# A change to a kernel

A Trainium2 kernel in Tile. Each change is traced through the code before it is run; then its result is given, and at the end why.

## The inputs

From the reference program:

~~~python
kernel_name = 'mk_cond_seq_d2_seqx_r4_2eda0f'
~~~

The reference program's inputs, by name, type and shape:

~~~text
x: float32 [128, 64, 256]
itok_B_0_2: int32 [128]
itok_B_0_15: int32 [128]
L0_cond_w1_nr: float32 [256, 256]
L0_cond_b1_nr: float32 [256]
L0_cond_w2_nr: float32 [256, 256]
L0_cond_b2_nr: float32 [256]
L0_cond_w1_tsr: float32 [256, 256]
L0_cond_b1_tsr: float32 [256]
L0_cond_w2_tsr: float32 [256, 256]
L0_cond_b2_tsr: float32 [256]
L0_cond_w1_sr: float32 [256, 512]
L0_cond_b1_sr: float32 [512]
L0_cond_w2_sr: float32 [512, 256]
L0_cond_b2_sr: float32 [256]
L0_cond_w3_sr: float32 [256, 256]
L0_cond_b3_sr: float32 [256]
L0_cond_gamma: float32 [256]
L0_cond_beta: float32 [256]
L1_cond_down_W: float32 [64, 256]
L1_cond_down_b: float32 [64]
L1_cond_up_W: float32 [256, 64]
L1_cond_up_b: float32 [256]
L1_cond_expert_W: float32 [16, 64, 64]
L1_cond_expert_b: float32 [16, 64]
L1_cond_domain_emb: float32 [16, 64]
L1_cond_ln_gamma: float32 [256]
L1_cond_ln_beta: float32 [256]
~~~

## The kernel

This version passes the check below.

~~~python
from contextlib import ExitStack
import numpy as np
import concourse.bass as bass
import concourse.bacc as bacc
import concourse.tile as tile
from concourse import mybir
from concourse.bass_utils import run_bass_kernel_spmd
F32 = mybir.dt.float32
F16 = mybir.dt.float16
I32 = mybir.dt.int32
U8 = mybir.dt.uint8
AF = mybir.ActivationFunctionType
ALU = mybir.AluOpType
AX = mybir.AxisListType
ET = mybir.EngineType
PSUM = bass.MemoryType.PSUM
P = 128
B, S, H, A, E = 128, 64, 256, 64, 16
SC = 64.0
EPS = 1e-5
NE = E + 2
LEAD = 5
NMAX = {"S": 32, "N": 34, "T": 32}
BASE = {"S": 0, "N": 32, "T": 66}
NT = 98
SLOTS = 4 * NT
FAR = 1000.0
BIG = 8192.0
YD = H + A
AHEAD = 3
LAST = 100
XBYTES = P * 2 * S * 4
UBYTES = P * 2 * H * 2
XMAX = (B - 1) * XBYTES
UMAX = (NE - 1) * UBYTES
class Pack:
    def __init__(self, **parts):
        self.at, n = {}, 0
        for k, a in parts.items():
            self.at[k] = (n, a.shape[1:])
            n += int(np.prod(a.shape[1:]))
        self.array = np.ascontiguousarray(
            np.concatenate([a.reshape(a.shape[0], -1) for a in parts.values()], axis=1)
        )
    def view(self, t, k):
        n, shape = self.at[k]
        v = t[:, n : n + int(np.prod(shape))]
        if len(shape) == 2:
            v = v.rearrange("p (a b) -> p a b", a=shape[0])
        return v
def layout(x, itok_B_0_2, itok_B_0_15, **w):
    f = lambda a: np.ascontiguousarray(np.asarray(a))
    w = {k.replace("L0_cond_", "").replace("L1_cond_", ""): f(v) for k, v in w.items()}
    two = lambda a: f(a.reshape(-1, P, a.shape[1]).transpose(1, 0, 2))
    col = lambda a: f(a.reshape(-1, P).T)
    rep = lambda a, n=P: f(np.broadcast_to(a.reshape(1, -1), (n, a.size)))
    r = np.arange(P, dtype=np.float32)
    packs = {
        "ids": Pack(cls=f(itok_B_0_2).reshape(B, 1), dom=f(itok_B_0_15).reshape(B, 1)),
        "pc": Pack(tri=(r[:, None] < r[None, :]).astype(np.float32), bid=r[:, None],
                   ident=np.eye(P, dtype=np.float32)),
        "pd": Pack(dwT=two(w["down_W"].T), gamc=col(w["gamma"]), betc=col(w["beta"]),
                   dwb=np.tile(w["down_b"], 2).reshape(P, 1), b1s=col(w["b1_sr"]), b2s=col(w["b2_sr"]),
                   b1n=col(w["b1_nr"]), b1t=col(w["b1_tsr"]), bos=col(w["b3_sr"]), bon=col(w["b2_nr"]),
                   bot=col(w["b2_tsr"])),
        "w1s": Pack(w=two(w["w1_sr"])),
        "wos": Pack(wo=two(w["w3_sr"]), woT=two(w["w3_sr"].T)),
        "w2s": Pack(w=two(w["w2_sr"])),
        "wn": Pack(w1=two(w["w1_nr"]), wo=two(w["w2_nr"]), woT=two(w["w2_nr"].T)),
        "wt": Pack(w1=two(w["w1_tsr"]), wo=two(w["w2_tsr"]), woT=two(w["w2_tsr"].T)),
        "rows": Pack(gam=rep(w["gamma"], 1), lng=rep(w["ln_gamma"], 1), lnb=rep(w["ln_beta"], 1)),
        "brow": Pack(n=rep(w["b2_nr"], 1), t=rep(w["b2_tsr"], 1), upb=rep(w["up_b"], 1), beta=rep(w["beta"], 1)),
        "ex": Pack(w=f(np.concatenate([w["expert_W"]] * 2, axis=1).transpose(1, 0, 2))),
        "eb": Pack(b=f(w["expert_b"].T), emb=f(w["domain_emb"].T)),
        "upT": Pack(w=f(np.concatenate([w["up_W"].T, w["up_W"].T], axis=0))),
    }
    arrays = {"xT": f(f(x).reshape(B, S, 2, P).transpose(0, 3, 2, 1)).reshape(B, P, 2 * S)}
    arrays.update({k: p.array for k, p in packs.items()})
    return arrays, packs
class Builder:
    def __init__(self, tc, nc, d, packs, out):
        self.tc, self.nc, self.d, self.packs, self.out = tc, nc, d, packs, out
    def sb(self, name, shape, dt=F32):
        return self.sp.tile(shape, dt, name=name)
    def load(self, name, eng=None, dt=F32, rows=None):
        src = self.d[name]
        n = rows or src.shape[0]
        t = self.sb("i_" + name, [n, src.shape[1]], dt)
        (eng or self.nc.sync).dma_start(t, src.to_broadcast([n, src.shape[1]]) if rows else src)
        pack = self.packs[name]
        return {k: pack.view(t, k) for k in pack.at}
    def build(self):
        tc = self.tc
        with ExitStack() as es:
            es.enter_context(tc.manual_schedule())
            self.sp = es.enter_context(tc.tile_pool(name="sp", bufs=1))
            self.pp = es.enter_context(tc.tile_pool(name="pp", bufs=1, space=PSUM))
            self.y = [self.pp.tile([P, 2, 512], F32, name=f"y{i}") for i in range(2)]
            self.hid = [self.pp.tile([P, 512], F32, name=f"hid{i}") for i in range(2)]
            self.pdTb = self.pp.tile([P, 4, P], F32, name="pdT")
            self.pdT = self.pdTb[:, 0]
            self.pup = self.pp.tile([P, 2, H], F32, name="pup")
            dp = es.enter_context(tc.tile_pool(name="dp", bufs=1, space=bass.MemoryType.DRAM))
            self.utd = dp.tile([NE, P, 2 * H], F16, name="utd")
            self.buffers()
            self.prologue()
            self.cascade()
    def buffers(self):
        t2 = lambda n, s, dt=F32: [self.sb(f"{n}{i}", s, dt) for i in range(2)]
        self.xr = [self.sb(f"xr{i}", [P, 4, 2 * S]) for i in range(AHEAD + 1)]
        self.xfirst = {(c, p): self.sb(f"xf{c}{p}", [P, 4, 2 * S]) for c in "NT" for p in range(AHEAD)}
        self.xh1, self.xl1 = t2("xh", [P, 2, 258], F16), t2("xl", [P, 2, 258], F16)
        self.xh, self.xl = ([t[:, :, 0:256] for t in ts] for ts in (self.xh1, self.xl1))
        self.g, self.gh, self.gl = t2("g", [P, 2, 256]), t2("gh", [P, 2, 256], F16), t2("gl", [P, 2, 256], F16)
        self.s1g = self.sb("s1g", [P, 4, 256])
        self.s1h, self.s1l = self.sb("s1h", [P, 4, 256], F16), self.sb("s1l", [P, 4, 256], F16)
        self.st = t2("st", [P, 12])
        self.v, self.rs, self.nm1 = t2("v", [P, 4]), t2("rs", [P, 4]), t2("nm1", [P, 2])
        self.ds = t2("ds", [P, 2, A])
        self.zt = t2("zt", [P, 2, H])
        self.hg, self.t1, self.t2 = t2("hg", [P, P]), t2("t1", [P, 2, P], F16), t2("t2", [P, 2, P], F16)
        self.u = t2("u", [P, 4, 2 * H], F16)
        self.y2, self.o = t2("y2", [P, 2, H]), t2("o", [P, 2, H])
        self.idx = {c: self.sb("idx" + c, [P, LEAD], I32) for c in "SNT"}
        self.lu = {c: self.sb("lu" + c, [1, 4], I32) for c in "SNT"}
        self.lf = self.sb("lf", [P, 1], F16)
    def split(self, src, hi, lo, scale=SC, dve=False):
        nc = self.nc
        if dve:
            nc.vector.tensor_scalar(hi, src, scale, None, ALU.mult)
        else:
            nc.scalar.activation(hi, src, AF.Copy, scale=scale)
        nc.vector.scalar_tensor_tensor(lo, src, scale, hi, ALU.mult, ALU.subtract)
    def split_pool(self, src, wide, hi, lo):
        nc = self.nc
        nc.scalar.activation(wide, src, AF.Copy, scale=SC)
        nc.scalar.activation(hi, src, AF.Copy, scale=SC)
        nc.gpsimd.tensor_tensor(lo, wide, hi, ALU.subtract)
    def prologue(self):
        nc, sb = self.nc, self.sb
        V = nc.vector
        ids = self.load("ids", dt=I32)
        pc = self.load("pc", eng=nc.scalar)
        exw = self.load("ex")["w"]
        upT = self.upT = self.load("upT", eng=nc.scalar)["w"]
        pd = self.pd = self.load("pd", eng=nc.scalar)
        w1s = self.load("w1s", eng=nc.scalar)["w"]
        w2s = self.load("w2s", eng=nc.scalar)["w"]
        self.ident, self.bid, self.tri = pc["ident"], pc["bid"], pc["tri"]
        rowS = sb("rowS", [P, 128])
        nc.gpsimd.iota(rowS, [[1, 128]], base=-int(FAR), channel_multiplier=0, allow_small_or_imprecise_dtypes=True)
        self.mhalf = sb("mhalf", [P, 4])
        nc.gpsimd.memset(self.mhalf, -0.5)
        warm = sb("warm", [P, 4])
        nc.scalar.activation(warm, self.mhalf, AF.Gelu)
        self.ut = sb("ut", [P, NE, 2 * H], F16)
        nc.gpsimd.memset(self.ut[A:P, :, H : 2 * H], 0.0)
        row = sb("row", [P, SLOTS])
        nc.gpsimd.iota(row, [[1, SLOTS]], base=0, channel_multiplier=0, allow_small_or_imprecise_dtypes=True)
        ones = sb("ones", [P, P])
        nc.gpsimd.memset(ones, 1.0)
        avg = sb("avg", [P, P])
        nc.gpsimd.memset(avg, 1.0 / H)
        base = sb("base", [P, 4])
        nc.gpsimd.memset(base[:, 0:1], 0.0)
        nc.gpsimd.memset(base[:, 1:2], 4.0 * BASE["N"])
        nc.gpsimd.memset(base[:, 2:3], 4.0 * BASE["T"])
        for i in range(2):
            nc.gpsimd.memset(self.t1[i][A:P], 1.0)
        self.W = {}
        for c in "NT":
            self.W[c + "b"] = sb("bias" + c, [P, YD], F16)
            nc.gpsimd.memset(self.W[c + "b"], 0.0)
        self.one16 = sb("one16", [P, P], F16)
        nc.gpsimd.memset(self.one16, 1.0)
        m = sb("m", [P, 4])
        V.tensor_scalar(m[:, 0:1], ids["cls"], 2, None, ALU.is_equal)
        bid16 = sb("bid16", [P, 1], F16)
        V.tensor_copy(bid16, self.bid)
        pr, pr2 = self.hid
        nc.tensor.matmul(pr[:, 0:1], self.tri, m[:, 0:1], start=True, stop=True)
        dS = sb("dS", [P, 1])
        V.scalar_tensor_tensor(dS, m[:, 0:1], -FAR, pr[:, 0:1], ALU.mult, ALU.add)
        oh = sb("oh", [P, SLOTS], F16)
        V.tensor_scalar(oh[:, 0:128], rowS, dS, None, ALU.is_equal)
        nc.tensor.matmul(pr2[0:1, 0:128], bid16, oh[:, 0:128], start=True, stop=True)
        self.tx = sb("tx", [1, 128], I32)
        V.tensor_scalar(self.tx, pr2[0:1, 0:128], float(XBYTES), None, ALU.mult)
        for p in range(AHEAD):
            self.fetch_x("S", p, self.values(self.tx[:, 4 * p : 4 * p + 4], XMAX))
            if p == 0:
                self.late_wos = self.load("wos")
        self.eb = self.load("eb")
        self.brow = self.load("brow", rows=33)
        rk, ms = sb("rk", [P, 8]), sb("ms", [P, 1])
        ti, ti2 = sb("ti", [P, 4], I32), sb("ti2", [P, 4], I32)
        tf = self.tf = sb("tf", [P, 4])
        cnt = sb("cnt", [P, 3])
        cnti = self.cnti = sb("cnti", [P, 6], I32)
        dest, ev = sb("dest", [P, 1]), sb("ev", [P, 4])
        ev16 = sb("ev16", [P, 1], F16)
        dg = sb("dg", [P, 2, A])
        dgc = self.dgc = sb("dgc", [P, 2, A])
        pdt = self.pdT
        b32 = sb("b32", [P, P], F16)
        self.idh, self.idl = sb("idh", [P, 2, P + A], F16), sb("idl", [P, 2, A], F16)
        def ranks():
            nc.tensor.matmul(pr[:, 0:4], self.tri, m, start=True, stop=True)
            nc.tensor.matmul(pr[:, 4:8], ones, m, start=True, stop=True)
        def average():
            for k in range(2):
                nc.tensor.matmul(pdt[:, 0:A], avg, dg[:, k], start=(k == 0), stop=(k == 1))
        ts, tt = V.tensor_scalar, V.tensor_tensor
        steps = [
            lambda: ts(m[:, 1:2], ids["cls"], 0, None, ALU.is_equal),
            lambda: ts(m[:, 2:3], ids["cls"], 1, None, ALU.is_equal),
            lambda: ts(ev[:, 0:1], ids["dom"], -1.0, float(E), ALU.max, ALU.min),
            lambda: V.tensor_reduce(ms, m[:, 0:3], AX.X, ALU.add),
            lambda: ts(ev[:, 1:2], ev[:, 0:1], -1.0, E + 1.0, ALU.is_equal, ALU.mult),
            lambda: ts(m[:, 3:4], ms, -1.0, 1.0, ALU.mult, ALU.add),
            ranks,
            lambda: ts(ev[:, 2:3], ev[:, 0:1], float(E), None, ALU.is_equal),
            lambda: ts(b32, self.bid.to_broadcast([P, P]), 32.0, -BIG, ALU.mult, ALU.add),
            lambda: tt(ev[:, 3:4], ev[:, 1:2], ev[:, 2:3], ALU.add),
            lambda: V.tensor_copy(rk, pr[:, 0:8]),
            lambda: tt(ev16, ev[:, 3:4], ev[:, 0:1], ALU.add),
            lambda: ts(ti, rk[:, 4:8], 3.0, None, ALU.add),
            lambda: tt(base[:, 0:3], base[:, 0:3], rk[:, 0:3], ALU.add),
            lambda: ts(ti2, ti, 2, None, ALU.arith_shift_right),
        ]
        steps2 = [
            lambda: V.tensor_copy(tf, ti2),
            lambda: ts(dg[:, 0], pd["dwT"][:, 0], pd["gamc"][:, 0:1], None, ALU.mult),
            lambda: ts(base[:, 3:4], tf[:, 1:2], 4.0, 4.0 * BASE["N"], ALU.mult, ALU.add),
            lambda: (ts(dg[:, 1], pd["dwT"][:, 1], pd["gamc"][:, 1:2], None, ALU.mult), average()),
            lambda: tt(base[:, 3:4], base[:, 3:4], rk[:, 3:4], ALU.add),
            lambda: V.tensor_copy(cnt, tf[:, 0:3]),
            lambda: tt(base, base, m, ALU.mult),
            lambda: tt(cnt[:, 1:2], tf[:, 1:2], tf[:, 3:4], ALU.add),
            lambda: V.tensor_reduce(dest, base, AX.X, ALU.add),
            lambda: ts(cnti[:, 0:3], cnt, float(LEAD), None, ALU.max),
            lambda: ts(oh, row, dest, None, ALU.is_equal),
            lambda: ts(cnti[:, 3:6], cnti[:, 0:3], 1, None, ALU.bitwise_and),
        ]
        for f in steps:
            f()
        ew = self.ew = sb("ew", [P, E, A], F16)
        nc.scalar.activation(ew, exw, AF.Copy, scale=SC)
        V.scalar_tensor_tensor(ew[A:P], exw[A:P], SC, ew[A:P], ALU.mult, ALU.subtract)
        self.uh, self.ul = sb("uh", [P, H], F16), sb("ul", [P, H], F16)
        self.split(upT, self.uh, self.ul)
        w1h, w1l = sb("w1sh", [P, 2, 2 * H], F16), sb("w1sl", [P, 2, 2 * H], F16)
        for k in range(2):
            self.split(w1s[:, k], w1h[:, k], w1l[:, k])
        self.W["S1"] = (w1h, w1l)
        self.b1 = sb("b1", [P, 4])
        bh, bl = self.xh1[0][:, :, 256], self.xl1[0][:, :, 256]
        V.tensor_copy(bh, pd["bos"])
        tt(bl, pd["bos"], bh, ALU.subtract)
        w2h, w2l = sb("w2sh", [P, 4, H], F16), sb("w2sl", [P, 4, H], F16)
        wide = sb("wide", [P, 4, H])
        self.expert_products(range(0, 3))
        for i in range(2):
            sl = slice(2 * i, 2 * i + 2)
            self.split_pool(w2s[:, sl], wide[:, sl], w2h[:, sl], w2l[:, sl])
            if i == 0:
                self.xsplit("S", 0)
        self.W["S2"] = (w2h, w2l)
        for f in steps2:
            f()
        nc.gpsimd.tensor_scalar(self.idh[:, 0, 0:P], self.ident, SC, None, ALU.mult)
        nc.gpsimd.tensor_scalar(self.idh[:, 1, A : A + P], self.ident, SC, None, ALU.mult)
        self.expert_splits(0)
        for k in range(2):
            tt(dgc[:, k], dg[:, k], pdt[:, 0:A], ALU.subtract)
        self.dest_ready = (row, oh, ev16, b32, bid16)
        self.expert_splits(1)
    def tables(self):
        nc, sb, V = self.nc, self.sb, self.nc.vector
        row, oh, ev16, b32, bid16 = self.dest_ready
        p1, p2 = self.pup.rearrange("p a b -> p (a b)"), self.pdTb.rearrange("p a b -> p (a b)")[:, 0:SLOTS]
        nc.tensor.matmul(p2[0:1], bid16, oh, start=True, stop=True)
        nc.tensor.matmul(p1[0:1, 0:SLOTS], ev16, oh, start=True, stop=True)
        self.tab = sb("tab", [1, NT + 1, 8], I32)
        nc.gpsimd.memset(self.tab[:, NT - AHEAD :, 0:4], 0)
        nc.gpsimd.memset(self.tab[:, 0, 4:8], 0)
        for o, ps, bytes_ in (
            (self.tab[:, 0 : NT - AHEAD, 0:4], p2[0:1, 4 * AHEAD :], XBYTES),
            (self.tab[:, 1:, 4:8], p1[0:1, 0:SLOTS], UBYTES),
        ):
            V.tensor_scalar(o, ps.rearrange("o (t j) -> o t j", j=4), float(bytes_), None, ALU.mult)
    def store_rows(self):
        nc, sb, V = self.nc, self.sb, self.nc.vector
        p1 = self.pdTb.rearrange("p a b -> p (a b)")
        r = sb("r32", [P, 1])
        for j in range(4):
            nc.gpsimd.iota(r[32 * j : 32 * j + 32], [[0, 1]], base=int(BIG), channel_multiplier=1,
                           allow_small_or_imprecise_dtypes=True)
        self.sidx = sb("sidx", [P, NT], I32)
        for j in range(4):
            s = slice(32 * j, 32 * j + 32)
            V.tensor_scalar(self.sidx[s], p1[s, 0:SLOTS].rearrange("p (t j) -> p t j", j=4)[:, :, j], r[s], None, ALU.add)
    def prep(self, c, w):
        self.split_first(c, w["w1"])
        self.out_products(c, w["woT"])
        self.out_weights(c, w["wo"])
    def out_products(self, c, woT):
        nc = self.nc
        pup = self.pup.rearrange("p a b -> p (a b)")
        for m in range(2):
            for k in range(2):
                nc.tensor.matmul(
                    pup[:, m * A : (m + 1) * A], woT[:, k, m * P : (m + 1) * P], self.dgc[:, k],
                    start=(k == 0), stop=(k == 1),
                )
        if c != "s":
            for k in range(2):
                nc.tensor.matmul(
                    pup[0:33, P : P + A], self.pd["bo" + c][:, k : k + 1].to_broadcast([P, 33]), self.dgc[:, k],
                    start=(k == 0), stop=(k == 1),
                )
    def out_weights(self, c, wo):
        sb, V = self.sb, self.nc.vector
        pup = self.pup.rearrange("p a b -> p (a b)")
        wd, br = sb(f"wd{c}", [P, 2, A]), sb(f"br{c}", [33, YD])
        V.tensor_copy(wd, pup[:, 0 : 2 * A].rearrange("p (m a) -> p m a", m=2))
        if c != "s":
            V.tensor_copy(br[:, P : P + A], pup[0:33, P : P + A])
        h, l = sb(f"wo{c}h", [P, 2, YD], F16), sb(f"wo{c}l", [P, 2, YD], F16)
        for s, o in ((slice(0, P), slice(0, P)), (slice(P, H), slice(P + A, YD))):
            self.split(wo[:, :, s], h[:, :, o], l[:, :, o], dve=True)
        self.split(wd, h[:, :, P : P + A], l[:, :, P : P + A], dve=True)
        self.W[c.upper() + "o"] = (h, l)
        if c == "s":
            return
        for s, o in ((slice(0, P), slice(0, P)), (slice(P, H), slice(P + A, YD))):
            V.tensor_copy(br[:, o], self.brow[c][:, s])
        bh, bl = sb(f"bh{c}", [33, YD], F16), sb(f"bl{c}", [33, YD], F16)
        self.split(br, bh, bl, dve=True)
        bias = self.W[c.upper() + "b"]
        V.tensor_copy(bias[0:1], bh[0:1])
        V.tensor_copy(bias[32:33], bl[32:33])
    def split_first(self, c, w):
        h, l = self.sb(f"w1{c}h", [P, 2, H], F16), self.sb(f"w1{c}l", [P, 2, H], F16)
        self.split(w, h, l)
        self.W[c.upper() + "1"] = (h, l)
    def factors(self):
        nc, V, row = self.nc, self.nc.vector, self.dest_ready[0]
        nn = NMAX["N"]
        nf = self.sb("nf", [P, nn])
        V.tensor_scalar(nf, row[:, 0:nn], self.tf[:, 1:2], None, ALU.is_lt)
        self.bn, self.nf16 = self.sb("bn", [P, 2, nn]), self.sb("nf16", [P, nn], F16)
        for k in range(2):
            V.tensor_scalar(self.bn[:, k], nf, self.pd["b1n"][:, k : k + 1], None, ALU.mult)
        V.tensor_copy(self.nf16, nf)
        self.sn = self.sb("sn", [P, nn])
        V.tensor_scalar(self.sn, nf, 1.0 / SC, None, ALU.mult)
    def expert_ps(self, i):
        t, b = ((0, 0), (1, 0), (0, 1), (1, 1), (0, 0), (1, 0), (1, 1), (1, 0))[i]
        return self.y[t][:, b].rearrange("p (e f) -> p e f", e=2)
    def expert_products(self, todo):
        nc, ew = self.nc, self.ew
        for i in todo:
            for j in range(2):
                w = ew[:, 2 * i + j]
                o = self.expert_ps(i)[:, j]
                for h in (0, A):
                    nc.tensor.matmul(o[h : h + A], w, self.uh, start=True, stop=False, tile_position=(0, h))
                for h in (0, A):
                    nc.tensor.matmul(o[h : h + A], w[0:A], self.ul[0:A], start=False, stop=True, tile_position=(0, h))
    def expert_splits(self, i):
        nc, ut = self.nc, self.ut
        s = slice(2 * i, 2 * i + 2)
        if i < E // 2:
            src, scale = self.expert_ps(i), 1.0 / SC
        else:
            src, scale = self.upT.unsqueeze(1).to_broadcast([P, 2, H]), SC
        nc.scalar.activation(ut[:, s, 0:H], src, AF.Copy, scale=scale)
        nc.vector.scalar_tensor_tensor(
            ut[0:A, s, H : 2 * H], src[0:A], scale, ut[0:A, s, 0:H], ALU.mult, ALU.subtract)
    def bias_operands(self):
        sb, V = self.sb, self.nc.vector
        self.bt, self.ub, self.dw2 = sb("bt", [A, NE]), sb("ub", [NE, H]), sb("dw2", [P, 2, 2, A])
        exb, emb = self.eb["b"], self.eb["emb"]
        V.tensor_tensor(self.bt[:, 0:E], exb, emb, ALU.add)
        V.tensor_copy(self.bt[:, E : E + 1], emb[:, 0:1])
        V.tensor_copy(self.bt[:, E + 1 : NE], emb[:, E - 1 : E])
        V.tensor_tensor(self.ub, self.brow["upb"][0:NE], self.brow["beta"][0:NE], ALU.add)
        for j in range(2):
            V.tensor_copy(self.dw2[:, :, j], self.pd["dwT"])
    def bias_products(self):
        nc = self.nc
        row, oh, ev16, b32, bid16 = self.dest_ready
        nc.tensor.matmul(self.pdTb.rearrange("p a b -> p (a b)")[:, 0:SLOTS], b32, oh, start=True, stop=True)
        nc.tensor.matmul(self.pup[0:NE, 0], self.bt, self.upT[0:A], start=True, stop=True)
        for k in range(2):
            nc.tensor.matmul(
                self.pup[:, 1, 0:1], self.dw2[:, k].rearrange("p a b -> p (a b)"), self.pd["betc"][:, k : k + 1],
                start=(k == 0), stop=(k == 1),
            )
    def biases(self):
        nc, sb, V, ut = self.nc, self.sb, self.nc.vector, self.ut
        self.db, bb = sb("db", [P, 1]), sb("bb", [NE, H])
        bbh, bbl = sb("bbh", [NE, H], F16), sb("bbl", [NE, H], F16)
        V.tensor_tensor(bb, self.pup[0:NE, 0], self.ub, ALU.add)
        V.tensor_tensor(self.db, self.pup[:, 1, 0:1], self.pd["dwb"], ALU.add)
        self.split(bb, bbh, bbl, dve=True)
        self.bb = bbh, bbl
    def read_counts(self):
        _, v = self.nc.values_load_multi_w_load_instructions(
            self.cnti[0:1, 0:6], min_val=0, max_val=max(NMAX.values()),
            skip_runtime_bounds_check_because="tile counts of at most 34",
        )
        self.counts = {
            c: self.nc.s_assert_within(n, LEAD, NMAX[c], skip_runtime_bounds_check_because="at least LEAD, see above")
            for c, n in zip("SNT", v[0:3])
        }
        self.odd = dict(zip("SNT", v[3:6]))
    def values(self, ap, hi, eng=ET.SP):
        _, v = self.nc.values_load_multi_w_load_instructions(
            ap, engines=[eng], min_val=0, max_val=hi,
            skip_runtime_bounds_check_because="batch numbers and expert rows worked out above",
        )
        return v
    def xbuf(self, c, p):
        return self.xfirst.get((c, p), self.xr[p % (AHEAD + 1)])
    def fetch_x(self, c, p, v):
        dst = self.xbuf(c, p)
        for j, n in enumerate(v):
            self.copy_from(dst[:, j], self.d["xT"], n, XBYTES)
    def copy_from(self, dst, src, start, size):
        src = src.rearrange("a p f -> (a p f)").bitcast(U8)[bass.ds(start, size)]
        self.nc.sync.dma_start(dst.bitcast(U8), src.rearrange("(p f) -> p f", p=P))
    def fetch_first(self, c, p):
        self.fetch_x(c, p, self.values(self.tab[:, BASE[c] + p - AHEAD, 0:4], XMAX))
    def fetch(self, c, p):
        v = self.values(self.tab[:, BASE[c] + p], XMAX)
        if p + AHEAD < NMAX[c]:
            self.fetch_x(c, p + AHEAD, v[0:4])
        return v[4:8]
    def fetch_u(self, c, p, v):
        for j in reversed(range(4)):
            e = self.nc.s_assert_within(v[j], 0, UMAX, skip_runtime_bounds_check_because="rows worked out above")
            dst = self.u[p % 2][:, j]
            if c == "S" and p < 2:
                self.nc.sync.dma_start(dst, self.ut[:, bass.ds(e // UBYTES, 1)].rearrange("p o f -> p (o f)"))
            else:
                self.copy_from(dst, self.utd, e, UBYTES)
    def xsplit(self, c, p):
        if p >= NMAX[c]:
            return
        nc = self.nc
        src = self.xbuf(c, p).rearrange("p j (k t) -> p k j t", k=2)
        h = self.xh[p % 2].rearrange("p k (j t) -> p k j t", j=4)
        l = self.xl[p % 2].rearrange("p k (j t) -> p k j t", j=4)
        if c == "S":
            for k in range(2):
                b = self.pd["bos"][:, k : k + 1]
                nc.scalar.activation(h[:, k], src[:, k], AF.Identity, bias=b)
                nc.vector.scalar_tensor_tensor(l[:, k], src[:, k], b, h[:, k], ALU.add, ALU.subtract)
        else:
            nc.scalar.activation(h, src, AF.Copy)
            nc.gpsimd.tensor_tensor(l, src, h, ALU.subtract)
    def mm3(self, out, w, m, rhs, nk):
        nc = self.nc
        (wh, wl), (rh, rl) = w, rhs
        order = [(a, rh, k) for k in range(nk) for a in (wh, wl)] + [(wh, rl, k) for k in range(nk)]
        for n, (a, b, k) in enumerate(order):
            nc.tensor.matmul(out, a[:, k, m * P : (m + 1) * P], b[:, k], start=(n == 0), stop=(n == 3 * nk - 1))
    def L1(self, c, p):
        nc = self.nc
        new = (c, p) == ("S", 0)
        x = (self.xh1[0], self.xl1[0]) if new else (self.xh[p % 2], self.xl[p % 2])
        for m in range(4 if c == "S" else 2):
            ps = self.hid[m % 2]
            if new:
                self.mm3(ps[:, 0:257], self.W["S1"], m, [t[:, :, 0:257] for t in x], 2)
                nc.vector.scalar_tensor_tensor(
                    self.b1[:, m : m + 1], ps[:, 256:257], -1.0 / SC, self.pd["b1s"][:, m : m + 1], ALU.mult, ALU.add)
            else:
                self.mm3(ps[:, 0:256], self.W[c + "1"], m, x, 2)
            ps = ps[:, 0:256]
            if c == "S":
                nc.scalar.activation(self.s1g[:, m], ps, AF.Gelu, bias=self.b1[:, m : m + 1], scale=1.0 / SC)
                if m % 2:
                    self.hl(*(t[:, m - 1 : m + 1] for t in (self.s1g, self.s1h, self.s1l)))
            elif c == "T":
                nc.scalar.activation(self.g[p % 2][:, m], ps, AF.Gelu, bias=self.pd["b1t"][:, m : m + 1], scale=1.0 / SC)
            else:
                nc.scalar.activation(
                    self.g[p % 2][:, m], ps, AF.Gelu, bias=self.bn[:, m, p : p + 1], scale=self.sn[:, p : p + 1])
    def hl(self, g, h, l):
        self.nc.scalar.activation(h, g, AF.Copy)
        self.nc.gpsimd.tensor_tensor(l, g, h, ALU.subtract)
    def ghi(self, p):
        self.nc.scalar.activation(self.gh[p % 2], self.g[p % 2], AF.Copy)
    def glo(self, p):
        self.nc.gpsimd.tensor_tensor(self.gl[p % 2], self.g[p % 2], self.gh[p % 2], ALU.subtract)
    def L2(self, p):
        nc = self.nc
        for m in range(2):
            ps = self.hid[m % 2][:, 0:256]
            self.mm3(ps, self.W["S2"], m, (self.s1h, self.s1l), 4)
            nc.scalar.activation(self.g[p % 2][:, m], ps, AF.Gelu, bias=self.pd["b2s"][:, m : m + 1], scale=1.0 / SC)
        self.ghi(p)
        self.glo(p)
    def X(self, c, p):
        nc = self.nc
        xh, xl = self.xh[p % 2], self.xl[p % 2]
        for par in range(2):
            y = self.y[p % 2][:, par]
            mm = lambda s, a, k, b, start=False: nc.tensor.matmul(
                y[:, s], a[:, k, par::2], b, start=start, stop=False)
            mid = slice(P, P + A)
            if c == "S":
                mm(slice(0, P + A), xh, 0, self.idh[:, 0], start=True)
                mm(slice(P + A, YD), xh, 1, self.idh[:, 1, A:])
                mm(mid, xh, 1, self.idh[:, 1, 0:A])
            else:
                f = self.one16
                if c == "N":
                    f = (self.lf if p >= LAST else self.nf16[:, p : p + 1]).to_broadcast([P, P])
                nc.tensor.matmul(y[:, 0:YD], f, self.W[c + "b"], start=True, stop=False)
                mm(slice(0, P + A), xh, 0, self.idh[:, 0])
                mm(slice(P, YD), xh, 1, self.idh[:, 1])
            for k in range(2):
                mm(mid, xh, k, self.idl[:, k])
            mm(slice(0, P + A), xl, 0, self.idh[:, 0])
            mm(slice(P, YD), xl, 1, self.idh[:, 1])
    def G(self, c, p):
        nc = self.nc
        wh, wl = self.W[c + "o"]
        gh, gl = self.gh[p % 2], self.gl[p % 2]
        for par in range(2):
            y = self.y[p % 2][:, par, 0:YD]
            order = [(gh, b, k) for k in range(2) for b in (wh, wl)] + [(gl, wh, k) for k in range(2)]
            for n, (a, b, k) in enumerate(order):
                nc.tensor.matmul(y, a[:, k, par::2], b[:, k], start=False, stop=(n == 5))
    def yv(self, p):
        y = self.y[p % 2][:, :, 0 : 2 * (P + A)].rearrange("p e (s c) -> p e s c", s=2)
        return y[:, :, :, 0:P]
    def stats1(self, p):
        V = self.nc.vector
        V.bn_stats(self.st[p % 2][:, 0:6], self.yv(p).rearrange("p e s c -> p s c e"))
    def var(self, back, fin):
        a, b = 0 if back else 2, 4 if fin else 2
        p = (back or fin)[1] % 2
        self.nc.vector.tensor_scalar(
            self.v[p][:, a:b], self.st[p][:, 2 + 3 * a : 3 * b : 3], 1.0 / H, SC * SC * EPS, ALU.mult, ALU.add)
    def pow(self, back, fin):
        a, b = 0 if back else 2, 4 if fin else 2
        p = (back or fin)[1] % 2
        self.nc.gpsimd.tensor_tensor(self.rs[p][:, a:b], self.v[p][:, a:b], self.mhalf[:, a:b], ALU.pow)
    def nmean1(self, p):
        self.nc.vector.scalar_tensor_tensor(
            self.nm1[p % 2], self.st[p % 2][:, 1:6:3], -1.0, self.rs[p % 2][:, 0:2], ALU.mult, ALU.mult)
    def dscale(self, p):
        for par in range(2):
            self.nc.scalar.activation(
                self.ds[p % 2][:, par], self.y[p % 2][:, par, P : P + A], AF.Copy, scale=self.rs[p % 2][:, par : par + 1],
            )
    def norm1(self, p):
        for par in range(2):
            self.nc.scalar.activation(
                self.zt[p % 2][:, par].rearrange("p (s c) -> p s c", s=2), self.yv(p)[:, par], AF.Identity,
                bias=self.nm1[p % 2][:, par : par + 1], scale=self.rs[p % 2][:, par : par + 1],
            )
    def dT(self, p):
        for par in range(2):
            self.nc.tensor.matmul(
                self.pdT[par * A : (par + 1) * A], self.ds[p % 2][:, par], self.ident, start=True, stop=True,
                tile_position=(0, par * A),
            )
    def dgelu(self, p):
        nc, t1, t2, g = self.nc, self.t1[p % 2], self.t2[p % 2], self.hg[p % 2]
        nc.scalar.activation(g, self.pdT, AF.Gelu, bias=self.db)
        for par, own in enumerate((slice(0, A), slice(A, P))):
            nc.scalar.activation(t2[own, par], g[own], AF.Copy)
        for par, own in enumerate((slice(0, A), slice(A, P))):
            nc.scalar.activation(t1[0:A, par], g[own], AF.Copy)
    def dlo(self, p):
        V, t2, g = self.nc.vector, self.t2[p % 2], self.hg[p % 2]
        for par, (own, other) in enumerate(((slice(0, A), slice(A, P)), (slice(A, P), slice(0, A)))):
            V.tensor_tensor(t2[other, par], g[own], t2[own, par], ALU.subtract)
    def up(self, p):
        nc = self.nc
        t1, t2, u = self.t1[p % 2], self.t2[p % 2], self.u[p % 2]
        for par in range(2):
            for n in range(2):
                for j in range(4):
                    s = slice(32 * j, 32 * j + 32)
                    o = self.pup[s, par]
                    if n == 0:
                        nc.tensor.matmul(o, t2[:, par, s], u[:, j, 0:H], start=True, stop=False, tile_position=(0, 32 * j))
                    else:
                        nc.tensor.matmul(
                            o, t1[0 : A + 2, par, s], u[0 : A + 2, j, H : 2 * H], start=False, stop=True,
                            tile_position=(0, 32 * j),
                        )
    def scaled(self, p):
        z = self.zt[p % 2]
        self.nc.vector.tensor_tensor(z, z, self.gam.unsqueeze(1).to_broadcast([P, 2, H]), ALU.mult)
    def second(self, p):
        self.nc.vector.tensor_tensor(self.y2[p % 2], self.zt[p % 2], self.pup, ALU.add)
    def stats2(self, p):
        V = self.nc.vector
        V.bn_stats(self.st[p % 2][:, 6:12], self.y2[p % 2].rearrange("p e c -> p c e"))
    def centred2(self, p):
        V, y2, st = self.nc.vector, self.y2[p % 2], self.st[p % 2]
        for par in range(2):
            V.scalar_tensor_tensor(
                y2[:, par], y2[:, par], st[:, 7 + 3 * par : 8 + 3 * par], self.lng, ALU.subtract, ALU.mult)
    def norm2(self, p):
        V, o, y2 = self.nc.vector, self.o[p % 2], self.y2[p % 2]
        for par in range(2):
            V.scalar_tensor_tensor(
                o[:, par], y2[:, par], self.rs[p % 2][:, 2 + par : 3 + par], self.lnb, ALU.mult, ALU.add)
    def store(self, c, p):
        if p >= LAST:
            k = self.tail.index(p)
            idx = self.idx[c][:, k : k + 1]
        else:
            idx = self.sidx[:, BASE[c] + p : BASE[c] + p + 1]
        inst = self.nc.gpsimd.indirect_dma_start(
            out=self.out.rearrange("b (r e) f -> (b r) (e f)", e=2),
            out_offset=bass.IndirectOffsetOnAxis(ap=idx, axis=0),
            in_=self.o[p % 2].rearrange("p e f -> p (e f)"), in_offset=None,
            bounds_check=B * 32 - 1, oob_is_err=False,
        )
        self.tc.declare_no_dep(inst.ins, group="stores", reason="each store is for batches of its own")
        self.tc.add_to_no_dep_group("stores", inst.ins)
    STEADY_S = "stats2 stats1 var dgelu pow store L2 early X dlo scaled L1 dscale centred2 nmean1 up second norm2 norm1 G dT xsplit"
    STEADY = "stats2 stats1 var dgelu pow store L1 X dlo scaled ghi xsplit dscale centred2 nmean1 up second norm2 norm1 glo G dT"
    FIRST_S = "stats2 stats1 var leave dgelu X x0 pow L2 dlo scaled dscale centred2 nmean1 up second norm2 norm1 dT L1 G ghi glo store xsplit"
    FIRST = "dgelu stats2 stats1 var leave pow X x0 G dlo scaled dscale centred2 nmean1 up second norm2 norm1 L1 ghi store glo dT xsplit"
    GAP = "stats2 stats1 var dgelu pow xsplit L1 dlo scaled dscale ghi centred2 nmean1 up second norm2 norm1 glo store dT"
    TAIL = "dgelu stats2 stats1 var leave pow X store G dlo scaled dscale centred2 nmean1 up second norm2 norm1 dT"
    BY_CLASS = "L1 early X G store xsplit x0".split()
    def body(self, tiles, order, at={}, x0=None, nxt=None):
        cur, prev, back, last, fin, out = tiles
        v = None
        crossing = prev and not (cur and cur[0] == prev[0])
        if cur and not crossing and cur not in (("S", 0), ("S", 1)):
            v = self.fetch(*cur)
        parts = {
            "stats2": (self.stats2, fin), "stats1": (self.stats1, back), "dgelu": (self.dgelu, last),
            "store": (self.store, out), "L2": (self.L2, prev), "X": (self.X, prev), "dlo": (self.dlo, last),
            "scaled": (self.scaled, last), "L1": (self.L1, cur), "early": (self.L1, cur), "ghi": (self.ghi, cur), "glo": (self.glo, cur),
            "dscale": (self.dscale, back), "centred2": (self.centred2, fin), "nmean1": (self.nmean1, back),
            "up": (self.up, last), "second": (self.second, last), "norm2": (self.norm2, fin),
            "norm1": (self.norm1, back), "G": (self.G, prev), "dT": (self.dT, back),
            "x0": (self.xsplit, x0), "xsplit": (self.xsplit, nxt),
        }
        for name in order.split():
            if name == "leave":
                if prev and prev[1] == self.tail[-1]:
                    self.leave2(prev[0])
            elif name in ("var", "pow"):
                if back or fin:
                    getattr(self, name)(back, fin)
            else:
                f, t = parts[name]
                if t:
                    f(*t) if name in self.BY_CLASS else f(t[1])
            if name in at:
                v = at[name]() or v
        if "fetch" in at:
            at["fetch"]()
        if crossing:
            self.fetch_u(*prev, self.values(self.lu[prev[0]], UMAX))
            if cur:
                self.fetch(*cur)
        elif prev:
            self.fetch_u(*prev, v)
        if "end" in at:
            at["end"]()
    def steady(self, c, p, at={}):
        t = [(c, p - i) if p >= i else None for i in range(6)]
        early = c == "S" and p in (1, 2)
        order = self.STEADY_S if c == "S" else self.STEADY
        order = order.replace(" L1" if early else " early", "")
        self.body(t, order, at, nxt=(c, p + 1))
    def cascade(self):
        tc, nc = self.tc, self.nc
        before = None
        for c in "SNT":
            if before is None:
                self.opening()
            else:
                self.turn(before, c)
            with ExitStack() as es:
                for p in range(LEAD, NMAX[c]):
                    es.enter_context(tc.If(self.counts[c] > p))
                    self.steady(c, p)
            before = c
        self.turn(before, None)
    def opening(self):
        nc = self.nc
        first = lambda c, p: lambda: self.fetch_first(c, p)
        def splits(*todo):
            for i in todo:
                self.expert_splits(i)
        def zero_mid():
            self.out_products("s", self.late_wos["woT"])
            self.expert_products(range(3, 6))
            for k, s in ((0, slice(P, P + A)), (1, slice(0, A))):
                self.split(self.dgc[:, k], self.idh[:, k, s], self.idl[:, k], dve=True)
        def zero_split():
            splits(2, 3)
            self.out_weights("s", self.late_wos["wo"])
        def zero_end():
            splits(4)
            self.bias_operands()
            self.tables()
            self.fetch("S", 0)
            return self.fetch("S", 1)
        def one_early():
            splits(5)
        def one_mid():
            self.expert_products(range(6, 8))
            self.bias_products()
        def loads():
            self.wn, self.wt = self.load("wn"), self.load("wt")
            rows = self.load("rows", rows=P)
            self.gam, self.lng, self.lnb = rows["gam"], rows["lng"], rows["lnb"]
            for i in range(2):
                nc.sync.dma_start(self.ut[A + i : A + i + 1, :, H : 2 * H], self.bb[i])
        def keep():
            nc.gpsimd.dma_start(self.utd.rearrange("e p f -> p e f"), self.ut)
            for p in range(AHEAD):
                self.fetch_first("N", p)
        def one():
            splits(6, 7, 8)
            self.biases()
            self.store_rows()
        def two():
            self.prep("n", self.wn)
            self.factors()
            nc.gpsimd.tensor_scalar(self.gam, self.gam, SC, None, ALU.mult)
        def three():
            self.prep("t", self.wt)
            self.read_counts()
        s = lambda p: ("S", p) if p >= 0 else None
        plan = (
            {"L1": zero_mid, "xsplit": zero_split},
            {"L2": zero_end, "early": one_early, "G": one_mid, "xsplit": one, "fetch": loads},
            {"xsplit": two, "end": keep},
            {"xsplit": three},
            {},
        )
        for p, at in enumerate(plan):
            self.steady("S", p, at)
    def turn(self, a, c):
        with self.tc.If(self.odd[a] == 1) as odd:
            self.change(a, c, LAST + 4, 1)
        with odd.Else():
            self.change(a, c, LAST + 5, 0)
    def change(self, a, c, L, gap):
        self.leave(a, L)
        tile = lambda q: (c, q) if q >= 0 else (a, L + 1 + q)
        if not c:
            for p in range(LEAD):
                t = [(a, L + 1 + p - i) if 1 + p <= i else None for i in range(6)]
                self.body(t, self.TAIL)
            return
        for p in range(-gap, LEAD):
            if p < 0 or (p == 0 and not gap):
                t = [None if gap else (c, 0)] + [(a, L + 1 - i) for i in range(1, 6)]
                self.body(t, self.FIRST_S if a == "S" else self.FIRST, x0=(c, 0), nxt=(c, 1) if not gap else None)
            elif p == 0:
                t = [(c, 0), None] + [(a, L + 1 - i) for i in range(1, 5)]
                self.body(t, self.GAP, nxt=(c, 1))
            else:
                t = [(c, p - i) if i <= p else (a, L + 1 + p - i + gap) if p - i + gap < 0 else None for i in range(6)]
                self.body(t, self.STEADY, nxt=(c, p + 1))
            if c == "N" and 0 <= p < AHEAD:
                self.fetch_first("T", p)
    def leave(self, a, L):
        n = self.counts[a]
        self.tail = [L - i for i in reversed(range(LEAD))]
        if a == "N":
            self.nc.vector.tensor_copy(self.lf, self.nf16[:, bass.ds(n - 1, 1)])
    def leave2(self, a):
        n = self.counts[a]
        self.nc.vector.tensor_copy(self.lu[a], self.tab[:, bass.ds(n + BASE[a], 1), 4:8].rearrange("o t j -> o (t j)"))
        self.nc.vector.tensor_copy(self.idx[a], self.sidx[:, bass.ds(n + (BASE[a] - LEAD), LEAD)])
def kernel(**inputs):
    arrays, packs = layout(**inputs)
    nc = bacc.Bacc("TRN2", target_bir_lowering=False, num_devices=1)
    d = {
        k: nc.dram_tensor(f"in_{k}", a.shape, mybir.dt.from_np(a.dtype), kind="ExternalInput").ap()
        for k, a in arrays.items()
    }
    out = nc.dram_tensor("out_0_dram", (B, S, H), F32, kind="ExternalOutput").ap()
    with tile.TileContext(nc) as tc:
        Builder(tc, nc, d, packs, out).build()
    r = run_bass_kernel_spmd(nc, [{f"in_{k}": a for k, a in arrays.items()}], core_ids=[0])
    return r.results[0]["out_0_dram"]
~~~

## The check

Each version is built for the chip and then run in the instruction-level simulator with its race detector on. The run must end, and the outputs must be finite and agree with the reference within bounds. A version can fail by a data race, a semaphore race, a deadlock, NaN or inf, wrong values, a read of memory that it has not written, or a refusal by the build. The simulator fills memory that was never written with NaN and refuses most reads of bytes that still belong to an earlier tile. Tile gives a tile its slot at its first write; tiles of one tag take their slots in the order in which the code first writes them, while other ready work may be reordered; a deadlock over slots is found when the kernel is built.

## Change 1, to the kernel above

~~~diff
--- before.py
+++ after.py
@@ -629,7 +629,7 @@
         )
         self.tc.declare_no_dep(inst.ins, group="stores", reason="each store is for batches of its own")
         self.tc.add_to_no_dep_group("stores", inst.ins)
-    STEADY_S = "stats2 stats1 var dgelu pow store L2 early X dlo scaled L1 dscale centred2 nmean1 up second norm2 norm1 G dT xsplit"
+    STEADY_S = "stats2 stats1 var dgelu pow store L2 early X dlo scaled L1 dscale centred2 xsplit nmean1 up second norm2 norm1 G dT"
     STEADY = "stats2 stats1 var dgelu pow store L1 X dlo scaled ghi xsplit dscale centred2 nmean1 up second norm2 norm1 glo G dT"
     FIRST_S = "stats2 stats1 var leave dgelu X x0 pow L2 dlo scaled dscale centred2 nmean1 up second norm2 norm1 dT L1 G ghi glo store xsplit"
     FIRST = "dgelu stats2 stats1 var leave pow X x0 G dlo scaled dscale centred2 nmean1 up second norm2 norm1 L1 ghi store glo dT xsplit"
~~~

### Trace

1. The diff has one hunk. In `STEADY_S` the name `xsplit` moves from the end, after `G dT`, to just after `centred2`, ahead of `nmean1 up second norm2 norm1 G dT`. It touches `xh`, `xl` and `xr`, and the position of every hook keyed `"xsplit"` in `opening`. No shape, tag or new operand appears.

2. Does the earlier split overwrite an operand still to be read? `xsplit(c, p+1)` writes `xh[(p+1)%2]`, the buffer of tile p-1. Its last reader is `X` for `prev`, which comes before `dlo`, so still before the new place. At p=7 the split writes `xh[0]`: `X` of tile 6 has been issued, and `L1` of tile 7 reads `xh[1]`. `G` reads `gh`, `gl` and weights only. Tile tracks the write-after-read on these tiles, so this part closes.

3. Is the source of the split loaded by then? `xbuf("S", p+1)` was fetched by an earlier body, or in the prologue for the first three tiles. `fetch` for `cur` stands ahead of the loop over names, so moving `xsplit` changes no fetch order. This closes.

4. The hooks come next. `body` runs `if name in at: v = at[name]() or v` directly after its name. In trip p=0 the plan is `{"L1": zero_mid, "xsplit": zero_split}`. Only `cur` exists, so `G` and `dT` do nothing, and `L1`, `zero_mid`, `xsplit`, `zero_split` keep their order.

5. In trip p=1 the plan is `{"L2": zero_end, "early": one_early, "G": one_mid, "xsplit": one, "fetch": loads}`. `early` is true, so ` L1` is removed. The old order gave `zero_end`, `one_early`, `one_mid`, `one`. The new order gives `zero_end`, `one_early`, `one`, `one_mid`. Does `one` need anything from `one_mid`?

6. `one` begins with `splits(6, 7, 8)`. For i=6 the source is `expert_ps(6)`, which is `y[1][:, 1]`, and for i=7 `y[1][:, 0]`. Their writer is `self.expert_products(range(6, 8))` in `one_mid`, now issued later. What do those banks hold? `zero_mid` put expert pair 3 in (1,1) and pair 5 in (1,0), while `X` of tile 0 writes `y[0]`. The read is therefore finite but stale: experts 12 to 15 receive the products of pairs 3 and 5. Tile orders by program order, so it keeps this wrong order rather than reporting a race.

7. `one` then calls `biases`, which reads `self.pup[0:NE, 0]` and `self.pup[:, 1, 0:1]`. Their writer is `bias_products`, also in `one_mid`. Earlier writes to `pup` are `out_products("s", ...)`, flat columns 0 to 127 on all partitions (the bias block is skipped for `c == "s"`), and `tables`, `p1[0:1, 0:SLOTS]`, columns 0 to 391 of partition 0 alone. `up` has not run, since `last` is `None` at p=1.

8. The read of `pup[0:18, 0]` covers columns 0 to 255, so columns 128 to 255 of partitions 1 to 17 have no writer. Column 256 of partitions 1 to 127, read for `db`, has none either. `y0`, `y1`, two `hid`, `pdT` and `pup` take 2+2+1+1+1+1 = 8 banks, each with one owner, so no earlier tile lies beneath. The simulator fills such bytes with NaN. Thus `bb` and `db` take NaN.

9. `store_rows` reads every fourth of `pdTb` columns 0 to 391 on all partitions. Before `bias_products` it holds `average` in columns 0 to 63 and the `tables` row in partition 0. The rest is unwritten too, so `sidx` is formed from NaN as well.

10. Does anything repair it? `loads` later copies `self.bb` into `self.ut`, and `dgelu` uses `bias=self.db`; neither is recomputed. Trips p=2 and p=3 hold `two` and `three` on `xsplit`, with no hook on `G`. `two` uses `pup` through its own `out_products`, so it closes.

11. Ranking: the stale expert products come first in code order but stop nothing by themselves. The first visible fault is the pair of `pup` reads in `biases`, certain on every schedule. Because unwritten memory is filled with NaN rather than refused, the forecast is NaN in `bb` and `db`, with a report of an unwritten read as the nearest alternative.

Verdict before the run: it produces NaN or inf (chance of passing: 2 in 100).

### Result

The version read memory that it had not written, or went out of bounds.

~~~text
RuntimeError: Attempt to read data for psum tensor pup_68 (id: 6) accessed memory that's partially uninitialized
~~~

## Trying a fix

Steps 7 and 8 found it: `pup_68` is `self.pup`, and "partially uninitialized" fits the `biases` reads before `bias_products`; the message does not say which one. Step 5's order is the root. Hook `one` must follow `one_mid`, so keying it to `dT` keeps the early `xsplit`.

~~~diff
--- before.py
+++ after.py
@@ -744,5 +744,5 @@
         plan = (
             {"L1": zero_mid, "xsplit": zero_split},
-            {"L2": zero_end, "early": one_early, "G": one_mid, "xsplit": one, "fetch": loads},
+            {"L2": zero_end, "early": one_early, "G": one_mid, "dT": one, "fetch": loads},
             {"xsplit": two, "end": keep},
             {"xsplit": three},
~~~

`G`, `one_mid`, `dT`, `one`, `loads` puts the expert products, `pup` and `pdTb` writes before their reads again. No tile or byte is added. `two` and `three` still run earlier: at p=2 `up` is absent, and at p=3 `prep` finishes with `pup` before `up` restarts it and `second` reads it. The remaining risk is an unseen dependency of these two hooks or the early split, which seems small. Chance of passing: 93 in 100.

The patched version passed the check.

The pass bears out the hook order: `one` again follows `one_mid`, and moving the single key to `dT` cures the fault rather than quieting the check; the patched version was not run on a chip. It keeps the whole early `xsplit` and adds no operation; only `one` loses its early place. Keying `one_mid` to `X` would also put it ahead of `one`, but no run tested that.

## Why change 1 failed

Program order sets which write a read follows: Tile makes a read wait for the writes that the code issued before it, and had no earlier writer of the missing columns to wait for. Before the change, the old place of `xsplit`, after `G dT`, kept `one` behind `one_mid`.

A chip would be harmed (not run): the Trainium skill's PSUM page says data persists from the previous kernel, so the unwritten bytes that `bb`, `db` and `sidx` are formed from would hold stale values (zeros there in the first kernel of a fresh process), and experts 12 to 15 would take stale products.

The trace in hindsight. The trace found the cause, but its forecast of the outcome was wrong: it put NaN first and the unwritten read only as "the nearest alternative". Steps 5, 7 and 8 decided the cause.

Step 8, "Thus `bb` and `db` take NaN", and step 11, "filled with NaN rather than refused", are false: the simulator refused the `pup` read. Step 9's NaN in `sidx` falls with them, as the run stopped earlier.

Step 3, "`fetch` for `cur` stands ahead of the loop over names", is false for ("S", 0) and ("S", 1): `zero_end` fetches both after `L2`. Its conclusion holds.

The second fault, stale expert products in step 6, is absent from the patched version, where `one_mid` again precedes `one`.

To carry over. When a name moves in an order string that also carries hooks, list the hooks keyed to every name it crosses, in each trip that has a plan, and check that each read in a hook or a name still follows the write it needs, and that no write now comes ahead of a read of the old value.
